# A change to a kernel

A Trainium2 kernel in raw Bass. Each change is traced through the code before it is run; then its result is given, and at the end why.

## The inputs

The reference program's inputs, by name, type and shape:

~~~text
x: float32 [16, 112, 256]
ctx_1024: float32 [16, 375, 256]
mask_Bx1xS2_ik1: int32 [16, 1, 375]
L0_xattn_Wq: float32 [256, 256]
L0_xattn_bq: float32 [256]
L0_xattn_Wk: float32 [256, 256]
L0_xattn_bk: float32 [256]
L0_xattn_Wv: float32 [256, 256]
L0_xattn_bv: float32 [256]
L0_xattn_Wo: float32 [256, 256]
L0_xattn_bo: float32 [256]
L0_xattn_g0: float32 [256]
L0_xattn_beta0: float32 [256]
L0_ffn_gate_w: float32 [256, 8]
L0_ffn_gate_b: float32 [8]
L0_ffn_rw1: float32 [8, 256, 512]
L0_ffn_rb1: float32 [8, 512]
L0_ffn_rw2: float32 [8, 256, 512]
L0_ffn_rb2: float32 [8, 512]
L0_ffn_rw3: float32 [8, 512, 256]
L0_ffn_rb3: float32 [8, 256]
L0_ffn_sw1: float32 [2, 256, 512]
L0_ffn_sb1: float32 [2, 512]
L0_ffn_sw2: float32 [2, 256, 512]
L0_ffn_sb2: float32 [2, 512]
L0_ffn_sw3: float32 [2, 512, 256]
L0_ffn_sb3: float32 [2, 256]
L1_xattn_Wq: float32 [256, 256]
L1_xattn_Wk: float32 [256, 256]
L1_xattn_Wv: float32 [256, 256]
L1_xattn_Wo: float32 [256, 256]
L1_ffn_W: float32 [256, 256]
L1_ffn_b: float32 [256]
L1_ffn_V_r: float32 [256, 32]
L1_ffn_C: float32 [256, 32]
~~~

## The kernel

This version passes the check below. Parts that the changes do not touch are left out, as marked.

~~~python
from contextlib import ExitStack
import concourse.bass as bass
from concourse import mybir
F32 = mybir.dt.float32
BF16 = mybir.dt.bfloat16
I32 = mybir.dt.int32
ALU = mybir.AluOpType
AX_X = mybir.AxisListType.X
ACT = mybir.ActivationFunctionType
P = 128
B, S, D = 16, 112, 256
K = 375
KC = 125
NKC = K // KC
KP = (NKC - 1) * KC + P
C = D // P
G = 4
NG = B // G
GS = G * S
E, SE, H = 8, 2, 512
HM = H // P
NH, HD = 16, 16
NT_E = B * S // P
REGION = B * S + P
ROWS = E * REGION + E * P
DONE = tuple((2 * (i + 1) * GS + E * (P - 1)) // P for i in range(NG))
NTILE = DONE[-1]
SEG = NG * E
# ... lines 29 to 43 left out
def first_layer(nc, ctx, stages, then, dram, x_res, xh_moe, weight1, weight2, slots, expert_row, row_base, weights, mhalf, ps, bank, ident, ones, tiles_ready, scattered, new_semaphore, pool_semaphore, block):
    def sb(name, shape, dt=F32):
        return ctx.enter_context(nc.sbuf_tensor(name, shape, dt))
# ... lines 47 to 49 left out
    (ctxT, ctxn, mask_i, drop, keep, sc, scm, probs, pT, uT, qT, xhT, xh), (wk1, wv1, cT, ka, kr, va), (sw1, sw2, sw3, gluT) = stages
    add = drop
# ... lines 52 to 82 left out
    before = sb("before", [S, S])
# ... lines 84 to 103 left out
    over = sb("over", [S, SEG, NT_E])
# ... lines 105 to 132 left out
    s.update({n: pool_semaphore(n) for n in ("mask_in0", "mask_in1")})
    NORMS = {("x", 0): 0, ("x", 1): 1, ("a", 0): 2, ("h", 0): 3, ("x", 2): 4, ("a", 1): 5, ("h", 1): 6, ("x", 3): 7,
# ... lines 135 to 191 left out
        for dst, name in ((before, "before"), (iota, "iota"), (lower, "lower"), (steps, "steps"), (tiles, "tiles"), (region, "region"), (partition, "partition")):
# ... lines 193 to 224 left out
    def _(pool):
# ... lines 226 to 244 left out
            pool.tensor_tensor(rstd[:], rstd[:], mhalf[:], ALU.pow).then_inc(s["rstd_ready"], 1)
        def add_bias(i):
            pool.wait_ge(s["sb3_ready"], 2)
            pool.wait_ge(s["xh1_ready"], (i + 1) * G)
            pool.tensor_tensor(x_res[:, i * G:(i + 1) * G, :], x_res[:, i * G:(i + 1) * G, :],
                               sb3_b[:, 0, :].unsqueeze(1).to_broadcast([S, G, D]), ALU.add).then_inc(s["sb3_added"], 1)
# ... lines 251 to 301 left out
    def _(v):
        V, done = nc.vector, s["dve"]
# ... lines 304 to 314 left out
        def normalized(what, i, dst, sign):
            v.wait_ge(s["mv_ready"], NORMS[what, i] + 1)
            v.wait_ge(s["rstd_ready"], NORMS[what, i] + 1)
            for j in range(G):
                V.tensor_scalar(dst(j), x_res[:, i * G + j, :], mv[:, j, 0:1], rstd[:, j:j + 1],
                                ALU.subtract, ALU.mult).then_inc(sign, 1)
# ... lines 321 to 469 left out
        def tiles_counted():
            V.memset(upto[:, 0, :], 0.0).then_inc(done, 1)
            v.wait_ge(done, n())
            V.tensor_tensor(over[:], counts[:].rearrange("p g e -> p (g e)").unsqueeze(2).to_broadcast([S, SEG, NT_E]),
                            steps[:].unsqueeze(1).to_broadcast([S, SEG, NT_E]), ALU.is_gt).then_inc(done, 1)
            v.wait_ge(done, n())
            V.tensor_reduce(upto[:, 1:, :].rearrange("p g e -> p (g e)"), over[:], axis=AX_X, op=ALU.add).then_inc(done, 1)
# ... lines 477 to 481 left out
            V.tensor_tensor(prod[:], lower[:].unsqueeze(1).to_broadcast([S, NG, E, E]),
                            ntile[:].unsqueeze(2).to_broadcast([S, NG, E, E]), ALU.mult).then_inc(done, 1)
# ... lines 484 to 486 left out
            V.tensor_tensor(first[:, 0:SEG].rearrange("p (g e) -> p g e", e=E), before_e[:],
                            before_g[:, 0:NG].unsqueeze(2).to_broadcast([S, NG, E]), ALU.add).then_inc(done, 1)
# ... lines 489 to 491 left out
        def segments_begun():
            v.wait_ge(done, n.now())
            V.tensor_tensor(started[:], tiles[:].unsqueeze(2).to_broadcast([S, NTILE, SEG]),
                            first[:, 1:].unsqueeze(1).to_broadcast([S, NTILE, SEG]), ALU.is_ge).then_inc(done, 1)
# ... lines 496 to 498 left out
        def experts_of_tiles():
# ... lines 500 to 510 left out
            V.tensor_copy(expert_row[:], expert_f[0:1, :]).then_inc(tiles_ready, 1)
            V.tensor_tensor(jump[:], at_first[:, 1:], at_first[:, 0:SEG], ALU.subtract).then_inc(done, 1)
            n()
        def rows_of_tiles():
            v.wait_ge(done, n.now())
            V.tensor_tensor(started[:], started[:], jump[:].unsqueeze(1).to_broadcast([S, NTILE, SEG]), ALU.mult).then_inc(done, 1)
# ... lines 517 to 526 left out
        def tiles_behind(k):
            v.wait_ge(done, n.now())
            V.tensor_tensor(behind, slot_f[:, k, :].unsqueeze(2).to_broadcast([S, B, NTILE]),
                            base_f[:].unsqueeze(1).to_broadcast([S, B, NTILE]), ALU.subtract).then_inc(done, 1)
# ... lines 531 to 581 left out
        at = n.now()
        scaled(0, at)
        at = n.now()
# ... lines 585 to 587 left out
        for i in range(1, NG):
# ... lines 589 to 624 left out
            at = n.now()
            glu(i - 1, 6)
            scaled(i, at)
            at = n.now()
# ... lines 629 to 680 left out
    def _(a):
        A = nc.scalar.activation
# ... lines 683 to 686 left out
        a.dma_start(ident[:], dram["identity"]).then_inc(s["ident_in"], 16)
        def turned_over(what, i, dst):
            for c in range(C):
                a.wait_ge(s["T_ps"], TURNS[what, i] * C + (c + 1))
                A(dst[:, c, :], bank[6 + c][:, 0:GS], ACT.Copy).then_inc(s["T_ready"], 1)
        def queries(i):
            for m in range(C):
                a.wait_ge(s["q_ps"], i * C + (m + 1))
                A(qT[:, m, :], bank[4 + m][:, 0:GS], ACT.Identity, bias=bqk[:, m:m + 1]).then_inc(s["q_ready"], 1)
        def gates_in_rows(i):
            a.wait_ge(s["lr_ps"], i + 1)
            A(lg_row[:], bank[6][0:E, 0:GS], ACT.Identity, bias=gb[:, 0:1]).then_inc(s["lr_ready"], 1)
        def exps(b):
            j = b % G
            a.wait_ge(s["max_ready"], b + 1)
            A(probs[:, b % 2, :], scm[:, b % 2, :], ACT.Exp, bias=nmx[:, j:j + 1], accum_out=rsum[:, j:j + 1]).then_inc(s["p_ready"], 1)
        def p_out(b):
# ... lines 704 to 706 left out
            A(pT[:, b % 2, :], bank[6][0:KC, 0:NKC * S], ACT.Copy).then_inc(s["pT_ready"], 1)
        def silus(i, m):
# ... lines 709 to 711 left out
            A(silu[:, m % 2, :], bank[up_in(i, m)[0]][:, 0:GS], ACT.Silu, bias=sb12[:, 0, m:m + 1]).then_inc(s["silu_ready"], 1)
        def keys(b):
# ... lines 714 to 716 left out
            A(ka[:, b % 2, 0, :, :], ps[:, 2:4, 0:KP], ACT.Copy).then_inc(s["k1_ready"], 1)
        def values(b):
# ... lines 719 to 723 left out
            A(va[0:KC, b % 2, 2, :, 0:HD], bank[hi][0:KC, 0:D].rearrange("p (h d) -> p h d", d=HD), ACT.Copy).then_inc(s["v_ready"], 1)
# ... lines 725 to 745 left out
        def gates_up(i):
            a.wait_ge(s["sub_ready"], i + 1)
            A(gates[:], gates[:], ACT.Exp).then_inc(s["exp_ready"], 1)
# ... lines 749 to 800 left out
    def _(t):
        mm = nc.tensor.matmul
# ... lines 803 to 807 left out
        def inputs_over(i):
            if i:
                t.wait_ge(s["o_read"], i * G)
            t.wait_ge(s["xh_ready"], (i + 1) * G)
            turn_over("x", i, lambda j: xh[:, j, :])
        def inputs_in(i):
            t.wait_ge(s["T_ready"], TURNS["x", i] * C + C)
# ... lines 815 to 838 left out
        def gated(i):
            t.wait_ge(s["T_ready"], TURNS["h", i] * C + C)
# ... lines 841 to 864 left out
        def o(b):
# ... lines 866 to 868 left out
            last.then_inc(s["o_ps"], 1)
        def up(i, m):
            if m == 0:
                t.wait_ge(s["shared_in"], 48)
                t.wait_ge(s["sh_read"], i * G)
                if i == 0:
                    t.wait_ge(s["v_ready"], G)
            elif i < NG - 1:
                t.wait_ge(s["glu_ready"], i * U + m)
            elif m > 1:
                t.wait_ge(s["glu_ready"], i * U + (m - 1))
            e, h = divmod(m, HM)
            for k, w in enumerate((sw1, sw2)):
                for c in range(C):
                    last = mm(bank[up_in(i, m)[k]][:, 0:GS], w[:, e, c, h * P:(h + 1) * P], x1T[:, c, :], start=c == 0, stop=c == C - 1)
            last.then_inc(s["p12_ps"], 1)
        def down(i, j):
            b = i * G + j
            if j < 2:
                t.wait_ge(s["glu_ready"], i * U + U)
            else:
                t.wait_ge(s["sh_read"], b - 1)
            for m in range(U):
                e, h = divmod(m, HM)
                last = mm(bank[j % 2][0:S, 0:D], gluT[:, m, j * S:(j + 1) * S], sw3[:, e, h, :], start=m == 0, stop=m == U - 1)
            last.then_inc(s["sh_ps"], 1)
# ... lines 895 to 913 left out
        def positions(i):
# ... lines 915 to 917 left out
            mm(bank[6][:, GE:2 * GE], ones[0:S, :], row, start=True, stop=True).then_inc(s["pos_ps"], 1)
# ... lines 919 to 937 left out
        mm(bank[5][0:S, 0:D], ones[0:1, 0:S], bo_row[:], start=False, stop=True).then_inc(s["fold_ps"], 1)
# ... lines 939 to 1054 left out
def routed_experts(nc, tensors, dram, expert_row, row_base, weights, ps, bank, ident, always, tiles_ready, scattered, new_semaphore, pool_semaphore):
# ... lines 1056 to 1062 left out
    s.update({n: pool_semaphore("c_" + n) for n in ("y_out0", "y_out1", "rb3_in0", "rb3_in1")})
    xg, yscr = dram["xg"], dram["yscr"]
    LAST = NTILE - 1
    def sync(sp):
        sp.wait_ge(tiles_ready, 2)
        sp.wait_ge(scattered, 16 * (2 * B + E))
        for n in range(NTILE):
            q = n % 2
            at = sp.value_load(row_base[0:1, n:n + 1], min_val=0, max_val=ROWS - P)
            if n >= 2:
                sp.wait_ge(s["rT_ps"], n - 1)
            sp.dma_start(rows[:, q, :], xg[bass.ds(at, P), :]).then_inc(s[f"rows_in{q}"], 16)
# ... lines 1075 to 1077 left out
            sp.dma_start(rb12[:, q, :], dram["rb12"][bass.ds(e, 1), :].to_broadcast([P, 2 * H])).then_inc(s[f"bias_in{q}"], 16)
    def gpsimd(pool, beside):
        pool.wait_ge(tiles_ready, 2)
        pool.wait_ge(scattered, 16 * (2 * B + E))
        def load_bias(n):
            e = pool.value_load(expert_row[0:1, n:n + 1], min_val=0, max_val=E - 1)
            pool.dma_start(rb3[:, n % 2, :], dram["rb3"][bass.ds(e, 1), :].to_broadcast([P, D])).then_inc(s[f"rb3_in{n % 2}"], 16)
# ... lines 1085 to 1095 left out
        V = nc.vector
# ... lines 1097 to 1119 left out
    def scalar(a, beside):
        A = nc.scalar.activation
        def rowsT_out(n):
            a.wait_ge(s["rT_ps"], n + 1)
            A(rowsT[:, n % 2, :], bank[0][:, 0:C * P], ACT.Copy).then_inc(s["rT_ready"], 1)
        def gT_out(n):
            a.wait_ge(s["gT_ps"], n + 1)
            A(gT[:, n % 2, :], bank[5], ACT.Copy).then_inc(s["gT_ready"], 1)
        def silu(n):
            a.wait_ge(s["h1_ready"], n + 1)
            A(h1[:, n % 2, :], h1[:, n % 2, :], ACT.Silu).then_inc(s["silu_ready"], 1)
# ... lines 1131 to 1139 left out
        gT_out(LAST)
    def tensor(t, beside):
        mm = nc.tensor.matmul
        def rows_T(n):
            q = n % 2
            t.wait_ge(s[f"rows_in{q}"], (n // 2 + 1) * 16)
            if n:
                t.wait_ge(s["rT_ready"], n)
# ... lines 1148 to 1156 stand in the diff
                    last = mm(bank[1 + 2 * q + k], rowsT[:, q, c * P:(c + 1) * P], w[:, e, c, :], start=c == 0, stop=c == C - 1)
                last.then_inc(s[sign], 1)
        def hidden_T(n):
            q = n % 2
            t.wait_ge(s["glu_ready"], n + 1)
# ... lines 1162 to 1170 stand in the diff
            for m in range(HM):
                last = mm(bank[6][:, 0:D], gT[:, q, m * P:(m + 1) * P], rw3[:, e, m, :], start=m == 0, stop=m == HM - 1)
            last.then_inc(s["y_ps"], 1)
# ... lines 1174 to 1196 stand in the diff
        "weights_in", "wf_ps", "wf_ready", "identb_ready", "below_ready", "scaled", "added", "mixed", "xh_ready",
# ... lines 1198 to 1204 stand in the diff
    NORMS = {("q", 0): 0, ("q", 1): 1, ("q", 2): 2, ("q", 3): 3, ("f", 0): 4, ("f", 1): 5, ("f", 2): 6, ("f", 3): 7}
    MV = 3 * NG
    TURNS = {("q", 0): 0, ("q", 1): 1, ("q", 2): 2, ("q", 3): 3, ("o", 0): 4, ("f", 0): 5, ("o", 1): 6, ("f", 1): 7,
             ("o", 2): 8, ("f", 2): 9}
# ... lines 1209 to 1214 left out
    AHEAD, LAST = slice(0, G - 1), slice(G - 1, G)
    TAIL = TN + 10 * C
    def pair_uses():
        for b in range(B - 1):
            what, i = blocks_in(b)
            ahead = [("score", b + 2, g) for g in range(8)] if b + 2 < B else [None] * 8
            uses = ahead[0:2] + [("out", b - 1) if b else None] + ahead[2:4] + [("over", what, i) if what else None]
            uses += ahead[4:7] + [("product", what, i) if what else None] + ahead[7:8]
            yield from (use for use in uses if use is not None)
    PAIR = {("score", b, g): g % 2 for b in range(2) for g in range(8)}
    PAIR.update({use: n % 2 for n, use in enumerate(pair_uses())})
    FILLED = {0: ("score", 1, 6), 1: ("score", 1, 7)}
# ... lines 1227 to 1234 stand in the diff
            return s["s_max"], use[1] * 8 + use[2] + 1
        if what == "out":
            return s["heads_ready"], (use[1] + 1) * 2
        if what == "over":
            return s["T_ready"], TN + TURNS[use[1:]] * C + C
        if use[1] == "q":
            return s["q1_ready"], (use[2] + 1) * C
# ... lines 1242 to 1247 stand in the diff
        at = ps[0:3 * NH, 7, GS:GS + S // 2] if b else ps[0:3 * NH, 0, 0:S // 2]
        return at.bitcast(BF16)
    def queries_in(b):
        i = b // G
# ... lines 1252 to 1257 left out
    def load_keys(eng, b):
        for a in range(3):
            load_key_copies(eng, b, a)
# ... lines 1261 to 1284 left out
    def sync(sp):
        def load_values(b):
            sp.dma_start(vt[:, b % 2, :, :, :].rearrange("p c h d -> p (c h d)"), vscr[b]).then_inc(s[f"v_in{b % 2}"], 16)
        def maxima(b):
            i, j = divmod(b, G)
            sp.wait_ge(s["mT_ready"], b + 1)
            sp.wait_ge(s["below_ready"], min(i, 1) + 1)
            for k in range(3):
                sp.dma_start(qst[i % 2][DEPTH + k:DEPTH + k + 1, :, j * S:(j + 1) * S], mT[k * NH:(k + 1) * NH, b % 2, :]).then_inc(s[f"mrow_in{b % 2}"], 16)
# ... lines 1294 to 1300 stand in the diff
        load_context(sp, NV + 2)
        load_values(0)
        for b in range(NV, NV + 3):
            sp.wait_ge(s["v_ps"], b + 1)
# ... lines 1305 to 1307 left out
        for b in range(B):
            if b + 1 < B:
                maxima(b + 1)
            what, i = blocks_in(b)
# ... lines 1312 to 1324 stand in the diff
        pool.wait_ge(s["pool"], n())
        pool.tensor_tensor(rstd[:, js], rstd[:, js], mhalf[:, js], ALU.pow).then_inc(s["rstd_ready"], 1)
    def gather(pool, i, j):
        b = i * G + j
# ... lines 1329 to 1350 left out
    def gpsimd(pool, n):
        def combine(i):
            for j in range(G):
                for k in range(2):
# ... lines 1355 to 1357 left out
                    pool.tensor_tensor(x_res[:, i * G + j, :], x_res[:, i * G + j, :], yg[:, j, k, :], ALU.add).then_inc(s["added"], 1)
# ... lines 1359 to 1364 left out
        pool.memset(va[:, :, :, :, HD:HD + 1], 1.0).then_inc(s["va_ready"], 1)
        pool.wait_ge(s["va_ready"], 2)
        i = NG - 1
        for j in range(G):
            pool.wait_ge(s["p_ready"], (2 * j + 2) * NKC)
            gather(pool, i, j)
        combine(i)
        rstd_of(pool, n, NORMS["q", i])
        split_queries(pool, i)
        split_rest(pool, i)
        for i in range(NG - 1):
            rstd_of(pool, n, NORMS["f", i])
# ... lines 1377 to 1385 stand in the diff
            n()
        for j in range(js.start, js.stop):
            v.wait_ge(s["dve"], n.now() - (js.stop - 1 - j))
            if j < js.stop - 1:
# ... lines 1390 to 1392 left out
    def normalized(v, i, norm, js=slice(0, G)):
        v.wait_ge(s["mv_ready"], MV + norm + 1)
        v.wait_ge(s["rstd_ready"], MV + norm + 1)
        for j in range(js.start, js.stop):
            v.tensor_scalar(xh[:, j, :], x_res[:, i * G + j, :], mv[:, j, 0:1], rstd[:, j:j + 1],
                            ALU.subtract, ALU.mult).then_inc(s["xh_ready"], 1)
    def combined(v, i, j):
        b = i * G + j
        v.wait_ge(s[f"y_in{j}"], (i + 1) * 32)
        for k, w in enumerate((weight1, weight2)):
            if k:
                v.wait_ge(s["mixed"], 2 * b + 1)
            v.scalar_tensor_tensor(x_res[:, b, :], yg[:, j, k, :], w[:, b:b + 1], x_res[:, b, :], ALU.mult, ALU.add).then_inc(s["mixed"], 1)
    def vector_beside(v, n, m):
        if m == 13:
            v.tensor_copy(identb[:], ident[:]).then_inc(s["identb_ready"], 1)
            v.wait_ge(s["wf_ps"], 1)
            v.tensor_tensor(wf[:], wf[:], bank[7].rearrange("p (c n) -> p c n", c=C), ALU.add).then_inc(s["wf_ready"], 1)
# ... lines 1411 to 1419 left out
    def vector(v, n):
        V, done = nc.vector, s["dve"]
        def maximum(b, g):
            v.wait_ge(s["s_ps"], b * 8 + (g + 1))
            p = 2 * PAIR["score", b, g]
            V.tensor_reduce(mxh[:, 2 * g:2 * g + 2], ps[0:S, p:p + 2, 0:K], axis=AX_X, op=ALU.max).then_inc(s["s_max"], 1)
        def negated_parts(b):
# ... lines 1427 to 1430 left out
            V.tensor_scalar(mparts[:, slot, 0, :], mxh[:], -1.0, None, ALU.mult).then_inc(s["m_ready"], 1)
            v.wait_ge(s["m_ready"], base + 1)
            V.scalar_tensor_tensor(mr[:, slot, :], mxh[:], -1.0, mparts[:, slot, 0, :], ALU.mult, ALU.subtract).then_inc(s["m_ready"], 1)
            v.wait_ge(s["m_ready"], base + 2)
            V.tensor_copy(mparts[:, slot, 1, :], mr[:, slot, :]).then_inc(s["m_ready"], 1)
            v.wait_ge(s["m_ready"], base + 3)
            V.tensor_tensor(mparts[:, slot, 2, :], mr[:, slot, :], mparts[:, slot, 1, :], ALU.subtract).then_inc(s["m_ready"], 1)
        def turned(b):
            if b >= 2:
                v.wait_ge(s[f"mrow_in{b % 2}"], b // 2 * 48)
            v.wait_ge(s["mT_ps"], b + 1)
# ... lines 1442 to 1448 stand in the diff
                            rec[:].unsqueeze(2).to_broadcast([S, NH, HD]), ALU.mult).then_inc(s["heads_ready"], 1)
# ... lines 1450 to 1469 stand in the diff
        for g in range(2):
            maximum(1, g)
        turned(0)
        for g in range(2, 8):
            maximum(1, g)
# ... lines 1475 to 1490 stand in the diff
            elif kind == "q":
                v.wait_ge(s["added"], 2 * G)
                mean_var(v, n, k)
# ... lines 1494 to 1525 stand in the diff
        a.wait_ge(s["q_ps"], i * C + (m + 1))
        if m == 0 and i:
            a.wait_ge(s["q3_ready"], i)
        nc.scalar.activation(qr[:, m, :], at[:, 0:GS], ACT.Copy, scale=0.25).then_inc(s["q1_ready"], 1)
    def chunk_out(a, what, i, c, at):
        a.wait_ge(s["T_ps"], TN + TURNS[what, i] * C + (c + 1))
        nc.scalar.activation(xhT[:, c, :], at[:, 0:GS], ACT.Copy).then_inc(s["T_ready"], 1)
# ... lines 1533 to 1541 left out
    def scalar_beside(a, m):
# ... lines 1543 to 1547 left out
        if 3 <= m < 6:
            dst, name = ((vrT, "vr_t"), (cfT, "cf_t"), (wf, "wf_t"))[m - 3]
            a.dma_start(dst[:], dram[name].rearrange("(c p) n -> p c n", p=P) if dst is wf else dram[name]).then_inc(s["weights_in"], 16)
        elif 6 <= m < 8:
            dst, name = ((wq1, "wq1_t"), (wo1, "wo1_t"))[m - 6]
            a.dma_start(dst[:], dram[name].rearrange("(c p) n -> p c n", p=P)).then_inc(s["weights_in"], 16)
        elif m == 8:
            a.dma_start(bf_b[:], dram["bf"].rearrange("(o n) -> o n", o=1).to_broadcast([S, D])).then_inc(s["weights_in"], 16)
# ... lines 1556 to 1561 left out
        for i, t in since(m):
# ... lines 1563 to 1568 left out
            elif t == 12:
                store_queries(a, i)
            elif t == 14 and i == 0:
                load_queries(a, 0)
    def scalar(a):
        A = nc.scalar.activation
        def late_values(b):
            lo, hi = late_banks(b)
            a.wait_ge(s["v_ps"], b + 1)
            A(va[:, b - NV, 0:2, :, 0:HD], bank[lo][0:KC, :].rearrange("p (c h d) -> p c h d", c=2, d=HD), ACT.Copy)
            A(va[:, b - NV, 2, :, 0:HD], bank[hi][0:KC, 0:D].rearrange("p (h d) -> p h d", d=HD), ACT.Copy).then_inc(s["v_ready"], 1)
# ... lines 1580 to 1592 stand in the diff
                a.wait_ge(s[f"y_in{j}"], (i + 1) * 32)
                for k, w in enumerate((weight1, weight2)):
                    A(yg[:, j, k, :], yg[:, j, k, :], ACT.Copy, scale=w[:, b:b + 1]).then_inc(s["scaled"], 1)
        def exps(b, q, ks=range(NKC)):
            for k in ks:
                a.wait_ge(s["st_ps"], (b * 4 + q) * NKC + (k + 1))
                A(pT[:, q % 2, k, :], bank[4 + k][0:KC, 0:QUAD * S], ACT.Exp).then_inc(s["p_ready"], 1)
        def keep_outputs(b):
            a.wait_ge(s["pv_ps"], b + 1)
            A(outT[:].rearrange("p q t -> p (q t)"), bank[7][:, 0:GS], ACT.Copy).then_inc(s["outT_ready"], 1)
        def load_values(b):
            a.dma_start(vt[:, b % 2, :, :, :].rearrange("p c h d -> p (c h d)"), vscr[b]).then_inc(s[f"v_in{b % 2}"], 16)
# ... lines 1605 to 1607 left out
        load_keys(a, 2)
# ... lines 1609 to 1612 left out
        load_queries(a, 1)
        late_values(NV + 3)
        late_values(NV + 4)
# ... lines 1616 to 1654 stand in the diff
    def chunk_over(t, src, c, at):
        for j in range(G):
            last = nc.tensor.transpose(at[:, j * S:(j + 1) * S], src[:, j, c * P:(c + 1) * P], ident[0:S, 0:S])
        last.then_inc(s["T_ps"], 1)
    def query_half(t, m, at):
        for c in range(C):
            last = nc.tensor.matmul(at[:, 0:GS], wq1[:, c, m * P:(m + 1) * P], xhT[:, c, :], start=c == 0, stop=c == C - 1)
        last.then_inc(s["q_ps"], 1)
    def tensor_beside(t, m, part):
        if m == 12 and part == 0:
            t.wait_ge(s["weights_in"], 16 * 6)
# ... lines 1666 to 1668 left out
        for i, tt in since(m):
            if tt == 7:
                if part == 0:
                    t.wait_ge(s["xh_ready"], (NORMS["q", i] + 1) * G)
# ... lines 1673 to 1676 left out
                else:
                    t.wait_ge(s["T_ready"], TN + TURNS["q", i] * C + 1)
                chunk_over(t, xh, part, bank[7])
            elif tt == 8:
                if part == 0:
                    t.wait_ge(s["T_ready"], TN + TURNS["q", i] * C + C)
# ... lines 1683 to 1685 left out
    def tensor(t):
        mm = nc.tensor.matmul
# ... lines 1688 to 1704 left out
        def queries(i):
            t.wait_ge(s["T_ready"], TN + TURNS["q", i] * C + C)
            for m in range(C):
                query_half(t, m, pair_bank(("product", "q", i), m))
        def project(what, i, w, sign):
            t.wait_ge(s["T_ready"], TN + TURNS[what, i] * C + C)
            for j in range(G):
                for c in range(C):
                    last = mm(o_of(PAIR["product", what, i], j), xhT[:, c, j * S:(j + 1) * S], w[:, c, :], start=c == 0, stop=c == C - 1)
                last.then_inc(s[sign], 1)
# ... lines 1715 to 1724 left out
        def arrived(b):
            t.wait_ge(s[f"k_in{b % 4}"], (b // 4 + 1) * 3 * 16)
            semaphore, value = queries_in(b)
            t.wait_ge(semaphore, value)
        def transposed(b, q, ks=range(NKC)):
            i, j = divmod(b, G)
            for k in ks:
                if b or q:
                    t.wait_ge(s["p_ready"], (b * 4 + (q - 1)) * NKC + (k + 1))
                for h in range(QUAD):
                    last = mm(bank[4 + k][:, h * S:(h + 1) * S], kst[b % 4][:, QUAD * q + h, k * KC:k * KC + P],
                              qst[i % 2][:, QUAD * q + h, j * S:(j + 1) * S], start=True, stop=True)
                last.then_inc(s["st_ps"], 1)
        def outputs(b, q):
            t.wait_ge(s["p_ready"], (b * 4 + q) * NKC + NKC)
            for k in range(NKC):
                for h in range(QUAD):
                    values = vt[0:KC, b % 2] if b < NV else va[:, b - NV]
                    last = mm(bank[7][32 * h:32 * h + HD + 1, q * S:(q + 1) * S], values[:, k, QUAD * q + h, :],
                              pT[:, q % 2, k, h * S:(h + 1) * S], start=k == 0, stop=k == NKC - 1)
            if q == 3:
                last.then_inc(s["pv_ps"], 1)
# ... lines 1747 to 1753 stand in the diff
        scores(0, 1)
        t.wait_ge(s["xh_ready"], EARLY * G)
        t.wait_ge(routed["y_ready"], NTILE)
        for c in range(C):
            chunk_over(t, xh, c, bank[7 - c])
# ... lines 1759 to 1762 left out
        t.wait_ge(s["T_ready"], TN + EARLY * C)
# ... lines 1764 to 1788 left out
        for b in range(B - 1):
            what, i = blocks_in(b)
            ahead_of = b + 2 < B
            def score(g):
# ... lines 1793 to 1798 stand in the diff
            if b < NV:
# ... lines 1800 to 1827 stand in the diff
                    t.wait_ge(s["heads_ready"], (i + 1) * G * 2)
                else:
                    t.wait_ge(s["xh_ready"], (NORMS[what, i] + 1) * G)
                turn_over(what, i, heads[:, i * G:(i + 1) * G, :] if what == "o" else xh)
# ... lines 1832 to 1840 stand in the diff
                queries(i)
            elif what == "o":
# ... lines 1843 to 1905 stand in the diff
    with ExitStack() as ctx, ExitStack() as semaphores:
        def sb(name, shape, dt=F32):
            return ctx.enter_context(nc.sbuf_tensor(name, shape, dt))
# ... lines 1909 to 1912 left out
        ps = ctx.enter_context(nc.psum_tensor("ps", [P, 8, 512], F32))
        bank = [ps[:, k, :] for k in range(8)]
        ident = sb("ident", [P, P])
        ones = sb("ones", [P, P])
        x_res = sb("x_res", [S, B, D])
# ... lines 1918 to 1921 left out
        expert_row = sb("expert_row", [1, NTILE], I32)
# ... lines 1923 to 1926 left out
        for name, shape, dt in (
                ("xg", [ROWS, D], F32), ("yscr", [NTILE * P, D], F32), ("kscr", [B, 3, P, C * KP], BF16),
                ("vscr", [B, P, NKC * NH * (HD + 1)], F32), ("qscr", [NG, 3, P, C * GS], BF16)):
            dram[name] = nc.dram_tensor(name, shape, dt, kind="Internal").ap()
        with ExitStack() as lent:
            own = named(lent, (
                ("cT_1", [P, C, KP], F32), ("cT_2", [P, C, KP], F32), ("kst_1", [P, NH, KP], BF16), ("vt", [P, 2, NKC, NH, HD + 1], F32),
# ... lines 1934 to 1940 stand in the diff
                ("ctxT", [P, G, C, KP], F32), ("ctxn", [KC, G, NKC, D], F32), ("mask_i", [S, 2, K], I32), ("drop", [S, G, K], F32),
                ("keep", [S, G, K], F32), ("sc", [S, 2, K], F32), ("scm", [S, 2, K], F32), ("probs", [S, 2, K], F32),
                ("pT", [KC, 2, NKC * S], F32), ("uT", [P, 2, C * S], F32), ("qT", [P, C, GS], F32), ("xhT", [P, C, GS], F32),
                ("xh", [S, G, D], F32)))
            named(lent, (("to_64K", [P, 336], F32),))
            projected = named(lent, (
                ("wk1", [P, C, D], F32), ("wv1", [P, C, D], F32), ("cT", [P, 3, C, KP], F32), ("ka", [P, 2, 3, C, KP], BF16),
                ("kr", [P, C, KP], F32), ("va", [P, 2, NKC, NH, HD + 1], F32)))
# ... lines 1949 to 1953 left out
        def then(first):
# ... lines 1955 to 1958 left out
            ahead = named(ctx, (
# ... lines 1960 to 1966 left out
            return experts, second_layer(nc, (own, ahead), first, routed, dram, outs["out"], x_res, weight1, weight2, slots, mhalf,
                                         ps, bank, ident, sem, sem)
        block = ctx.enter_context(nc.Block())
        first_layer(nc, lent, (attention, projected, (sw1, sw2, sw3, gluT)), then, dram, x_res, xh_moe, weight1, weight2,
                    slots, expert_row, row_base, weights, mhalf, ps, bank, ident, ones, tiles_ready, scattered, sem, sem, block)
# ... lines 1972 to 2014 left out
~~~

## The check

Each version is built for the chip and then run in the instruction-level simulator with its race detector on. The run must end, and the outputs must be finite and agree with the reference within bounds. A version can fail by a data race, a semaphore race, a deadlock, NaN or inf, wrong values, a read of memory that it has not written, or a refusal by the build. The simulator fills memory that was never written with NaN and refuses most reads of bytes that still belong to an earlier tile.

## Change 1, to the kernel above

~~~diff
--- before.py
+++ after.py
@@ -1148,9 +1148,10 @@
             for c in range(C):
                 last = nc.tensor.transpose(bank[0][:, c * P:(c + 1) * P], rows[:, q, c * P:(c + 1) * P], ident[:])
             last.then_inc(s["rT_ps"], 1)
-        def up(n):
+        def expert_of(n):
+            return t.value_load(expert_row[0:1, n:n + 1], min_val=0, max_val=E - 1)
+        def up(n, e):
             q = n % 2
-            e = t.value_load(expert_row[0:1, n:n + 1], min_val=0, max_val=E - 1)
             t.wait_ge(s["rT_ready"], n + 1)
             for k, (w, sign) in enumerate(((rw1, "p1_ps"), (rw2, "p2_ps"))):
                 for c in range(C):
@@ -1162,9 +1163,8 @@
             for m in range(HM):
                 last = nc.tensor.transpose(bank[5][:, m * P:(m + 1) * P], h2[:, q, m * P:(m + 1) * P], ident[:])
             last.then_inc(s["gT_ps"], 1)
-        def down(n):
+        def down(n, e):
             q = n % 2
-            e = t.value_load(expert_row[0:1, n:n + 1], min_val=0, max_val=E - 1)
             t.wait_ge(s["gT_ready"], n + 1)
             if n:
                 t.wait_ge(s["y_ready"], n)
@@ -1174,23 +1174,26 @@
         t.wait_ge(tiles_ready, 2)
         rows_T(0)
         rows_T(1)
-        up(0)
+        e = expert_of(0)
+        up(0, e)
         for n in range(1, NTILE):
+            ahead = expert_of(n)
             if n + 1 < NTILE:
                 rows_T(n + 1)
             hidden_T(n - 1)
-            up(n)
+            up(n, ahead)
             beside(t, n, 0)
-            down(n - 1)
+            down(n - 1, e)
             beside(t, n, 1)
+            e = ahead
         hidden_T(LAST)
-        down(LAST)
+        down(LAST, e)
     return {"sync": sync, "gpsimd": gpsimd, "vector": vector, "scalar": scalar, "tensor": tensor}, s
 def second_layer(nc, tensors, first, routed, dram, out, x_res, weight1, weight2, slots, mhalf, ps, bank, ident, new_semaphore, pool_semaphore):
     DEPTH = 3 * 2 * HD
     QUAD = 4
     yscr, kscr, vscr, qscr = (dram[n] for n in ("yscr", "kscr", "vscr", "qscr"))
-    ((cT_1, cT_2, kst_1, vt, qst_1, kst_2, kst_3, va, pT, outT, heads, res, mxh, mr, mparts, mT, rec),
+    ((cT_1, cT_2, kst_1, vt, qst_1, kst_2, kst_3, va, pT, outT, heads, xhL, mxh, mr, mparts, mT, rec),
      (wq1, wo1, wf, vrT, cfT, bf_b, identb, stat, mv, rstd, yg, xh, xhT, qa, qr, kst_0, qst_0, wv1, cT_0)) = tensors
     kst, qst, cT = (kst_0, kst_1, kst_2, kst_3), (qst_0, qst_1), (cT_1, cT_0, cT_2)
     s = {n: new_semaphore("d_" + n) for n in (
@@ -1198,7 +1201,7 @@
         "q_ps", "q1_ready", "q2_ready", "q3_ready", "q_out", "qs_in0", "qs_in1",
         "k_in0", "k_in1", "k_in2", "k_in3", "v_in0", "v_in1", "s_ps", "s_max", "m_ready", "mT_ps", "mT_ready", "clear", "ones_ready",
         "mrow_in0", "mrow_in1", "st_ps", "p_ready", "pv_ps", "outT_ready", "out_ps", "heads_ready", "o_ps", "x3_ready", "bf_added",
-        "f_ps", "res_ready", "res_out0", "res_out1", "res_out2", "res_out3")}
+        "f_ps", "fl_ps", "bl_added", "res_ready", "res_out")}
     s.update({n: pool_semaphore("d_" + n) for n in ("y_in0", "y_in1", "y_in2", "y_in3")})
     s.update({n: first[n] for n in ("mv_ready", "rstd_ready", "T_ps", "T_ready", "dve", "pool", "cT_in0", "cT_in1", "cT_in2", "wv1_in",
                                     "va_ready", "v_ps", "v_ready", "v_out0", "v_out1", "k_out0", "k_out1")})
@@ -1227,8 +1230,8 @@
     EARLIER = {}
     for use in pair_uses():
         EARLIER[use], FILLED[PAIR[use]] = FILLED[PAIR[use]], use
-    PAIR.update({("out", B - 2): 1, ("over", "f", NG - 2): 0, ("product", "f", NG - 2): 1, ("out", B - 1): 1})
-    AHEAD_PAIR = 1
+    PAIR.update({("out", B - 2): 1, ("over", "f", NG - 2): 0, ("over", "o", NG - 1): 1, ("product", "o", NG - 1): 0,
+                 ("product", "f", NG - 2): 1, ("product", "f", NG - 1): 0})
     def pair_read(use):
         what = use[0]
         if what == "score":
@@ -1242,6 +1245,9 @@
         return s["x3_ready" if use[1] == "o" else "res_ready"], (use[2] + 1) * G
     def pair_bank(use, k):
         return bank[2 * PAIR[use] + k]
+    AHEAD_BANKS = {"o": [pair_bank(("over", "o", NG - 1), c) for c in range(C)], "f": [bank[5], bank[7]]}
+    def out_bank(b):
+        return pair_bank(("out", b), 0) if b < B - 1 else bank[6]
     def o_of(pair, j):
         return bank[2 * pair + j // 2][0:S, (j % 2) * D:(j % 2 + 1) * D]
     def mT_at(b):
@@ -1294,7 +1300,7 @@
         def results(i):
             for j in range(G):
                 sp.wait_ge(s["res_ready"], i * G + (j + 1))
-                sp.dma_start(out[i * G + j], res[:, j, :]).then_inc(s[f"res_out{j}"], 16)
+                sp.dma_start(out[i * G + j], x_res[:, i * G + j, :]).then_inc(s["res_out"], 16)
         sp.wait_ge(routed["p2_ps"], NTILE)
         load_keys(sp, 1)
         load_context(sp, NV + 1)
@@ -1312,13 +1318,12 @@
             if what == "f":
                 results(i)
         results(NG - 1)
-        for j in range(G):
-            sp.wait_ge(s[f"res_out{j}"], 16 * NG)
-    def add_bias(pool, i, js=slice(0, G)):
-        pool.wait_ge(s["xh_ready"], NORMS["f", i] * G + js.stop)
+        sp.wait_ge(s["res_out"], 16 * B)
+    def add_bias(pool, i):
+        pool.wait_ge(s["xh_ready"], (NORMS["f", i] + 1) * G)
         pool.wait_ge(s["weights_in"], 16 * 6)
-        at = x_res[:, i * G + js.start:i * G + js.stop, :]
-        nc.gpsimd.tensor_tensor(at, at, bf_b[:].unsqueeze(1).to_broadcast([S, js.stop - js.start, D]), ALU.add).then_inc(s["bf_added"], 1)
+        at = x_res[:, i * G:(i + 1) * G, :]
+        nc.gpsimd.tensor_tensor(at, at, bf_b[:].unsqueeze(1).to_broadcast([S, G, D]), ALU.add).then_inc(s["bf_added"], 1)
     def rstd_of(pool, n, norm, js=slice(0, G)):
         pool.wait_ge(s["mv_ready"], MV + norm + 1)
         pool.tensor_scalar(rstd[:, js], mv[:, js, 1], EPS, None, ALU.add).then_inc(s["pool"], 1)
@@ -1377,9 +1382,7 @@
             add_bias(pool, i)
         i = NG - 1
         rstd_of(pool, n, NORMS["f", i], AHEAD)
-        add_bias(pool, i, AHEAD)
         rstd_of(pool, n, NORMS["f", i] + 1, LAST)
-        add_bias(pool, i, LAST)
     def mean_var(v, n, i, js=slice(0, G)):
         for j in range(js.start, js.stop):
             v.bn_stats(stat[:, j, :], x_res[:, i * G + j, :]).then_inc(s["dve"], 1)
@@ -1442,7 +1445,7 @@
             V.tensor_copy(mT[:, b % 2, :], mT_at(b)).then_inc(s["mT_ready"], 1)
         def finish(b):
             v.wait_ge(s["out_ps"], b + 1)
-            out_ps = pair_bank(("out", b), 0)[0:S, :].rearrange("p (h d) -> p h d", d=32)
+            out_ps = out_bank(b)[0:S, :].rearrange("p (h d) -> p h d", d=32)
             V.reciprocal(rec[:].unsqueeze(2), out_ps[:, :, HD:HD + 1]).then_inc(s["heads_ready"], 1)
             v.wait_ge(s["heads_ready"], b * 2 + 1)
             V.tensor_tensor(heads[:, b, :].rearrange("p (h d) -> p h d", d=HD), out_ps[:, :, 0:HD],
@@ -1450,20 +1453,27 @@
         def part_of(what, i, j):
             if i < NG - 1:
                 return o_of(PAIR["product", what, i], j), 2 * (j // 2) + 2
-            return (o_of(AHEAD_PAIR, j), min(2 * (j // 2) + 2, G - 1)) if j < G - 1 else (bank[4][0:S, 0:D], G)
+            return (o_of(PAIR["product", what, i], j), min(2 * (j // 2) + 2, G - 1)) if j < G - 1 else (bank[4][0:S, 0:D], G)
         def attended(i, js=slice(0, G)):
             for j in range(js.start, js.stop):
                 at, count = part_of("o", i, j)
                 v.wait_ge(s["o_ps"], i * G + count)
                 V.tensor_tensor(x_res[:, i * G + j, :], at, x_res[:, i * G + j, :], ALU.add).then_inc(s["x3_ready"], 1)
+        def bias_added(js):
+            at = x_res[:, (NG - 1) * G + js.start:(NG - 1) * G + js.stop, :]
+            V.tensor_tensor(at, at, bf_b[:].unsqueeze(1).to_broadcast([S, js.stop - js.start, D]), ALU.add).then_inc(s["bl_added"], 1)
         def results(i, js=slice(0, G)):
-            v.wait_ge(s["bf_added"], i + 1 + (i == NG - 1 and js == LAST))
+            if i < NG - 1:
+                v.wait_ge(s["bf_added"], i + 1)
+            else:
+                v.wait_ge(s["bl_added"], 1 + (js == LAST))
             for j in range(js.start, js.stop):
                 at, count = part_of("f", i, j)
-                v.wait_ge(s["f_ps"], i * G + count)
-                if i:
-                    v.wait_ge(s[f"res_out{j}"], i * 16)
-                V.tensor_tensor(res[:, j, :], at, x_res[:, i * G + j, :], ALU.add).then_inc(s["res_ready"], 1)
+                if i < NG - 1:
+                    v.wait_ge(s["f_ps"], i * G + count)
+                else:
+                    v.wait_ge(s["fl_ps"], count)
+                V.tensor_tensor(x_res[:, i * G + j, :], at, x_res[:, i * G + j, :], ALU.add).then_inc(s["res_ready"], 1)
         for g in range(8):
             maximum(0, g)
         negated_parts(0)
@@ -1475,16 +1485,14 @@
         negated_parts(1)
         v.wait_ge(s["v_ready"], B)
         V.memset(bank[7][:], 0.0).then_inc(s["clear"], 1)
-        for b in range(B):
+        for b in range(B - 1):
             what, i = blocks_in(b)
             kind, k = NORMALIZED.get(b, (None, None))
             ahead_of = b + 2 < B
             if ahead_of:
                 maximum(b + 2, 0)
-            if b + 1 < B:
-                turned(b + 1)
-            if ahead_of:
                 maximum(b + 2, 1)
+            turned(b + 1)
             if kind == "f":
                 v.wait_ge(s["x3_ready"], k * G + G)
                 mean_var(v, n, k)
@@ -1494,32 +1502,35 @@
             if b:
                 finish(b - 1)
             if ahead_of:
-                for g in range(2, 7):
+                for g in range(2, 5):
                     maximum(b + 2, g)
+            if kind is not None:
+                normalized(v, k, NORMS[kind, k])
+            if ahead_of:
+                maximum(b + 2, 5)
+                maximum(b + 2, 6)
             if what == "o":
-                attended(i, AHEAD)
+                attended(i)
             elif what == "f":
-                results(i, AHEAD)
+                results(i)
             if ahead_of:
                 maximum(b + 2, 7)
-            if kind is not None:
-                normalized(v, k, NORMS[kind, k])
-            if what == "o":
-                attended(i, LAST)
-            elif what == "f":
-                results(i, LAST)
-            if ahead_of:
                 negated_parts(b + 2)
+        finish(B - 2)
         i = NG - 1
         attended(i, AHEAD)
         v.wait_ge(s["x3_ready"], i * G + AHEAD.stop)
         mean_var(v, n, i, AHEAD)
+        finish(B - 1)
         normalized(v, i, NORMS["f", i], AHEAD)
-        finish(B - 1)
+        bias_added(AHEAD)
         attended(i, LAST)
         v.wait_ge(s["x3_ready"], i * G + LAST.stop)
         mean_var(v, n, i, LAST)
+        results(i - 1, slice(0, 2))
         normalized(v, i, NORMS["f", i] + 1, LAST)
+        bias_added(LAST)
+        results(i - 1, slice(2, G))
         results(i, AHEAD)
         results(i, LAST)
     def query_out(a, i, m, at):
@@ -1580,13 +1591,13 @@
         def turned_over(what, i):
             for c in range(C):
                 chunk_out(a, what, i, c, pair_bank(("over", what, i), c))
-        def ahead_turned(k):
+        def ahead_turned(k, banks):
             for c in range(C):
                 a.wait_ge(s["T_ps"], TAIL + k + c + 1)
-                A(xhT[:, c, 0:AHEAD.stop * S], bank[c][:, 0:AHEAD.stop * S], ACT.Copy).then_inc(s["T_ready"], 1)
+                A(xhL[:, c, 0:AHEAD.stop * S], banks[c][:, 0:AHEAD.stop * S], ACT.Copy).then_inc(s["T_ready"], 1)
         def last_turned(k):
             a.wait_ge(s["T_ps"], TAIL + k + 1)
-            A(xhT[:, :, AHEAD.stop * S:GS], bank[5][:, 0:C * S].rearrange("p (c t) -> p c t", c=C), ACT.Copy).then_inc(s["T_ready"], 1)
+            A(xhL[:, :, AHEAD.stop * S:GS], bank[6][:, 0:C * S].rearrange("p (c t) -> p c t", c=C), ACT.Copy).then_inc(s["T_ready"], 1)
         def scaled(i, js):
             for j in js:
                 b = i * G + j
@@ -1616,39 +1627,43 @@
         load_keys(a, 3)
         late_values(NV + 5)
         store_queries(a, EARLY - 1)
-        for b in range(B):
+        for b in range(B - 1):
             what, i = blocks_in(b)
-            exps(b, 0, range(1))
+            exps(b, 0, range(2))
             if b:
                 keep_outputs(b - 1)
                 if b + 1 < NV:
                     load_values(b + 1)
-            exps(b, 0, range(1, NKC))
+            exps(b, 0, range(2, NKC))
             if b == G + 2:
                 store_queries(a, NG - 1)
             exps(b, 1)
             if b in (G, 2 * G):
                 load_queries(a, b // G + 1)
-            if b == B - 1:
+            exps(b, 2, range(1))
+            if what is not None:
                 turned_over(what, i)
-                exps(b, 2)
-                ahead_turned(0)
-            else:
-                exps(b, 2, range(1))
-                if what is not None:
-                    turned_over(what, i)
-                exps(b, 2, range(1, NKC))
-            exps(b, 3)
-            if b + 4 < B:
-                load_keys(a, b + 4)
+            exps(b, 2, range(1, NKC))
+            exps(b, 3, range(1))
             if what == "q":
                 for m in range(C):
                     query_out(a, i, m, pair_bank(("product", what, i), m))
+            exps(b, 3, range(1, NKC))
+            if b + 4 < B:
+                load_keys(a, b + 4)
             if 2 <= b < 4:
                 scaled(NG - 1, range(2 * (b - 2), 2 * (b - 2) + 2))
-        keep_outputs(B - 1)
+        b = B - 1
+        keep_outputs(b - 1)
+        exps(b, 0)
+        turned_over("f", NG - 2)
+        exps(b, 1)
+        ahead_turned(0, AHEAD_BANKS["o"])
+        exps(b, 2)
+        exps(b, 3)
+        keep_outputs(b)
         last_turned(2)
-        ahead_turned(3)
+        ahead_turned(3, AHEAD_BANKS["f"])
         last_turned(5)
     def late_banks(b):
         return (6, 7) if b % 2 else (4, 5)
@@ -1747,7 +1762,7 @@
         def outputs_T(b):
             t.wait_ge(s["outT_ready"], b + 1)
             for q in range(QUAD):
-                last = nc.tensor.transpose(pair_bank(("out", b), 0)[0:S, q * P:(q + 1) * P], outT[:, q, :], ident[:])
+                last = nc.tensor.transpose(out_bank(b)[0:S, q * P:(q + 1) * P], outT[:, q, :], ident[:])
             last.then_inc(s["out_ps"], 1)
         arrived(0)
         scores(0, 0)
@@ -1793,6 +1808,9 @@
                 if ahead_of:
                     t.wait_ge(*pair_read(EARLIER["score", b + 2, g]))
                     scores(b + 2, g)
+            if ahead_of:
+                arrived(b + 2)
+            score(0)
             t.wait_ge(s[f"mrow_in{b % 2}"], (b // 2 + 1) * 48)
             if b < 4:
                 t.wait_ge(s["ones_ready"], b + 1)
@@ -1800,28 +1818,24 @@
                 t.wait_ge(s[f"v_in{b % 2}"], (b // 2 + 1) * 16)
             elif b == NV:
                 t.wait_ge(s["va_ready"], 2)
-            transposed(b, 0, range(1))
+            transposed(b, 0, range(2))
             if b:
                 outputs(b - 1, 3)
-            if ahead_of:
-                arrived(b + 2)
-            score(0)
-            transposed(b, 0, range(1, NKC))
             score(1)
+            transposed(b, 0, range(2, NKC))
+            transposed(b, 1, range(2))
             if b:
                 t.wait_ge(s["outT_ready"], b)
             maxima_T(b + 1)
-            transposed(b, 1, range(2))
             if b:
                 t.wait_ge(*pair_read(EARLIER["out", b - 1]))
                 outputs_T(b - 1)
+            transposed(b, 1, range(2, NKC))
+            score(2)
             t.wait_ge(s["mT_ready"], b + 2)
             outputs(b, 0)
-            score(2)
-            transposed(b, 1, range(2, NKC))
-            transposed(b, 2, range(1))
             score(3)
-            transposed(b, 2, range(1, NKC))
+            transposed(b, 2, range(2))
             if what is not None:
                 t.wait_ge(*pair_read(EARLIER["over", what, i]))
                 if what == "o":
@@ -1832,9 +1846,10 @@
             score(4)
             outputs(b, 1)
             score(5)
-            transposed(b, 3, range(2))
+            transposed(b, 2, range(2, NKC))
+            transposed(b, 3, range(1))
             score(6)
-            transposed(b, 3, range(2, NKC))
+            transposed(b, 3, range(1, 2))
             if what is not None:
                 t.wait_ge(*pair_read(EARLIER["product", what, i]))
             if what == "q":
@@ -1843,63 +1858,70 @@
                 project("o", i, wo1, "o_ps")
             elif what == "f":
                 project("f", i, wf, "f_ps")
+            transposed(b, 3, range(2, NKC))
             score(7)
             outputs(b, 2)
-        def ahead_over(src):
+        def ahead_over(src, banks):
             for c in range(C):
                 for j in range(AHEAD.stop):
-                    last = nc.tensor.transpose(bank[c][:, j * S:(j + 1) * S], src[:, j, c * P:(c + 1) * P], ident[0:S, 0:S])
+                    last = nc.tensor.transpose(banks[c][:, j * S:(j + 1) * S], src[:, j, c * P:(c + 1) * P], ident[0:S, 0:S])
                 last.then_inc(s["T_ps"], 1)
         def last_over(src):
             for c in range(C):
-                last = nc.tensor.transpose(bank[5][:, c * S:(c + 1) * S], src[:, LAST.start, c * P:(c + 1) * P], ident[0:S, 0:S])
+                last = nc.tensor.transpose(bank[6][:, c * S:(c + 1) * S], src[:, LAST.start, c * P:(c + 1) * P], ident[0:S, 0:S])
             last.then_inc(s["T_ps"], 1)
-        def project_part(js, w, sign):
+        def project_part(what, js, w):
             for j in range(js.start, js.stop):
-                at = o_of(AHEAD_PAIR, j) if js == AHEAD else bank[4][0:S, 0:D]
+                at = o_of(PAIR["product", what, NG - 1], j) if j < LAST.start else bank[4][0:S, 0:D]
                 for c in range(C):
-                    last = mm(at, xhT[:, c, j * S:(j + 1) * S], w[:, c, :], start=c == 0, stop=c == C - 1)
-                last.then_inc(s[sign], 1)
+                    last = mm(at, xhL[:, c, j * S:(j + 1) * S], w[:, c, :], start=c == 0, stop=c == C - 1)
+                last.then_inc(s["o_ps" if what == "o" else "fl_ps"], 1)
+        def project_one(i, j):
+            for c in range(C):
+                last = mm(o_of(PAIR["product", "f", i], j), xhT[:, c, j * S:(j + 1) * S], wf[:, c, :], start=c == 0, stop=c == C - 1)
+            last.then_inc(s["f_ps"], 1)
         b, i = B - 1, NG - 1
         last_heads = heads[:, i * G:(i + 1) * G, :]
+        outputs(b - 1, 3)
         t.wait_ge(s[f"mrow_in{b % 2}"], (b // 2 + 1) * 48)
         transposed(b, 0)
-        outputs(b - 1, 3)
-        transposed(b, 1)
         t.wait_ge(s["s_max"], B * 8)
         t.wait_ge(s["x3_ready"], i * G)
         t.wait_ge(s["heads_ready"], (b - 1) * 2)
         outputs_T(b - 1)
         t.wait_ge(s["xh_ready"], (NORMS["f", i - 1] + 1) * G)
         turn_over("f", i - 1, xh)
+        transposed(b, 1)
         outputs(b, 0)
         t.wait_ge(s["heads_ready"], b * 2)
-        project("f", i - 1, wf, "f_ps")
+        ahead_over(last_heads, AHEAD_BANKS["o"])
         transposed(b, 2)
-        ahead_over(last_heads)
         outputs(b, 1)
         t.wait_ge(s["T_ready"], TAIL + C)
-        t.wait_ge(s["res_ready"], i * G)
-        project_part(AHEAD, wo1, "o_ps")
+        project_part("o", slice(0, 1), wo1)
         transposed(b, 3)
+        project_part("o", slice(1, AHEAD.stop), wo1)
         outputs(b, 2)
         outputs(b, 3)
-        t.wait_ge(s["x3_ready"], i * G + 2)
+        project_one(i - 1, 0)
         outputs_T(b)
+        project_one(i - 1, 1)
+        project_one(i - 1, 2)
         t.wait_ge(s["heads_ready"], B * 2)
         last_over(last_heads)
+        t.wait_ge(s["xh_ready"], NORMS["f", i] * G + AHEAD.stop)
+        ahead_over(xh, AHEAD_BANKS["f"])
         t.wait_ge(s["T_ready"], TAIL + C + 1)
-        project_part(LAST, wo1, "o_ps")
-        t.wait_ge(s["xh_ready"], NORMS["f", i] * G + AHEAD.stop)
-        ahead_over(xh)
+        project_part("o", LAST, wo1)
         t.wait_ge(s["T_ready"], TAIL + 2 * C + 1)
         t.wait_ge(s["x3_ready"], i * G + AHEAD.stop)
-        project_part(AHEAD, wf, "f_ps")
+        project_part("f", slice(0, AHEAD.stop), wf)
+        project_one(i - 1, 3)
         t.wait_ge(s["xh_ready"], (NORMS["f", i] + 1) * G)
         last_over(xh)
         t.wait_ge(s["T_ready"], TAIL + 2 * C + 2)
         t.wait_ge(s["x3_ready"], NG * G)
-        project_part(LAST, wf, "f_ps")
+        project_part("f", LAST, wf)
     return {"sync": sync, "gpsimd": gpsimd, "vector": vector, "scalar": scalar, "tensor": tensor, "gpsimd_beside": gpsimd_beside,
             "vector_beside": vector_beside, "scalar_beside": scalar_beside, "tensor_beside": tensor_beside}
 def build_program(nc, dram, outs):
@@ -1934,7 +1956,7 @@
                 ("qst_1", [P, NH, GS], BF16), ("kst_2", [P, NH, KP], BF16), ("kst_3", [P, NH, KP], BF16),
                 ("d_va", [KC, B - NV, NKC, NH, HD + 1], F32),
                 ("d_pT", [KC, 2, NKC, GS], F32), ("outT", [P, 4, S], F32),
-                ("heads", [S, B, D], F32), ("res", [S, G, D], F32), ("mxh", [S, NH], F32), ("mr", [S, 2, NH], F32),
+                ("heads", [S, B, D], F32), ("xhL", [P, C, GS], F32), ("mxh", [S, NH], F32), ("mr", [S, 2, NH], F32),
                 ("mparts", [S, 2, 3, NH], BF16), ("mT", [3 * NH, 2, S], BF16), ("rec", [S, NH], F32)))
         with ExitStack() as lent:
             attention = named(lent, (
~~~

### Trace

1. Hunks in order.
   - Routed PE: one `expert_of(n)` load per tile, handed to `up` and `down`.
   - Second layer: `res` becomes `xhL` ([P,C,GS] F32, 3584 B in place of 4096 B).
   - Semaphores: `res_out0..3` become `fl_ps`, `bl_added`, `res_out`.
   - PAIR: new entries, plus `AHEAD_BANKS` (o: banks 2,3; f: banks 5,7) and `out_bank(15)` = bank 6.
   - SP: stores straight from `x_res`, with one final wait of 16*16=256.
   - Pool: no bias add for i=3.
   - DVE: results in place, loop over 15 blocks, `normalized` moved before `attended`/`results`, new tail with `bias_added`.
   - ACT: exps regrouped, loop over 15 blocks, new tail.
   - PE: score(0), transposes and products regrouped, new tail.

2. Expert loads. `expert_of(0)` follows `t.wait_ge(tiles_ready, 2)`. In trip n=1, `ahead` is tile 1, `up(1, ahead)` and `down(0, e)`, then `e = ahead`. At the end `down(LAST, e)` holds tile LAST. Two values are live at once, and each index matches the old one. Register allocation is not printed and nothing here contradicts it.

3. Allocation. `xhL` sits where `res` sat and is 512 B smaller, so only `mxh`…`rec` move, downwards. It is written first by `ahead_turned` (columns 0:336) and `last_turned` (336:448), before `project_part` reads those columns under T_ready. No unwritten column is read.

4. Stores. `results` writes x_res[b] and raises `res_ready`; SP waits `i * G + (j + 1)` before each store. DVE order is groups 0, 1, 2 (two halves), 3, so the count maps to the right rows. Does any later writer touch those rows? Pool's bias for i<3 precedes via `bf_added`, and group 3's bias and results are written by DVE. `res_out` is waited once, at the full 256, which sixteen stores of 16 alone can reach; this respects the Trainium skill's page DMA: Bandwidth & Descriptors, where only the full count means completion.

5. Does the earlier `normalized` overwrite xh while PE still reads it? A collision needs a block whose `what` is f or q together with a `kind`. The schedule's defining lines are left out, but TURNS orders q3,o0,f0,o1,f1,o2,f2. Kind f_k waits for x3_ready k*G+G at the block's start, so o_k was turned in an earlier block, and f_{k-1} and q3 earlier still. The o_ps waits in `attended(k)` then put those transposes in the past. The overlap cannot arise.

6. Loop pT and score banks, a middle block b.
   - PE: score 0, transposed(b,0) k0-1, outputs(b-1,3), score 1, (b,0) k2, (b,1) k0-1. ACT: exps(b,0) k0-1, keep_outputs(b-1), k2. (b,1) k0-1 need only exps k0-1, so no cycle.
   - exps(b,1) overwrites pT slot 1, last read by outputs(b-1,3), which precedes transposed(b,1) on PE; MATMULs complete in program order by the skill's TensorE page. outputs(b,0) precedes (b,2), and outputs(b,1) precedes (b,3), so both slots hold.
   - Bank 7: `outT_ready` b precedes maxima_T, and mT_ready b+2 precedes outputs(b,0).
   - DVE now runs max(b+2,1) before `turned(b+1)`; PE issues score 1 before maxima_T. Score 3 waits on the out read, and `finish(b-1)` precedes max 2. Score 7 needs score 6 read, and max 6 precedes `attended`. No cycle.
   - q block: ACT does exps(b,3) k0, then query_out. PE's (b,3) k1 needs exps(b,2) k1, already done, so the product is reached.
   - b=0: scores(2,0) waits s_max for ("score",1,6), which lies after turned(0) in DVE order, so bank 0's maxima are read.

7. Tail, PE first half. outputs_T(14) uses bank 2 after s_max 128, x3_ready 12, heads_ready 28: all earlier pair readers are past. turn_over f2 fills banks 0,1; ACT empties them into xhT. heads_ready 30 frees bank 2, and `ahead_over` fills banks 2,3. ACT order (exps 0, f2 out, exps 1, ahead, exps 2) matches PE order. After T_ready TAIL+2, o rows 0-2 go to banks 0,1: f2's read is finished, since TAIL is below that count. project_one(2,0) into bank 2 is likewise after ACT's read.

8. Could PE write a bank that DVE reads? `attended` j=0,1 wait o_ps 14, both bank 0 rows; j=2 waits 15 for bank 1. f2 rows 0,1 wait f_ps 10, both bank 2 rows; rows 2,3 wait 12, both bank 3 rows. fl_ps 2, 3, 4 treat banks 0, 1, 4 the same way. Product f AHEAD waits x3_ready 15, and LAST in bank 4 waits 16. The separate `fl_ps` matters, because fl rows come before project_one(2,3).

9. Banks 5,6,7. outputs_T(15) writes bank 6 after outputs(15,3) waited the last p_ready. last_over follows heads_ready 32. ahead_over(xh) enters bank 7 after outT_ready 16, and bank 5 was read by exps. The second last_over follows T_ready TAIL+5, beyond TAIL+3, at which ACT read bank 6. T_ps: ahead +1,+2, last +3, ahead +4,+5, last +6; ACT waits those numbers. Overwriting xhL follows the corresponding PE reads through T_ps.

10. Tail deadlock. DVE: finish(14), attended AHEAD, mean_var, finish(15), normalized AHEAD, attended LAST, results(2, 0:2), normalized LAST, results(2, 2:4). finish(15) needs out_ps 16, which needs only ACT. PE's xh_ready 31 comes from normalized AHEAD; its o LAST feeds attended LAST; project_one(2,3) comes before PE's wait for xh_ready 32. Pool's rstd needs mv_ready only, after add_bias(2) at xh_ready 28. Everything proceeds.

11. `bias_added` reads bf_b without waiting weights_in. Is it loaded? Pool's `add_bias` waits 96 (six loads), and DVE waited for `bf_added` in results(0) and results(1) earlier, so the load is ordered. Its x_res input is covered by the x3_ready 15 and 16 waits. It overwrites rows that `normalized` read just before on DVE; the skill's PSUM page gives VectorE a strict FIFO queue, and its VectorE page has an instruction start only when the pipe empties, with the visibility warning being about read-after-write. That read-after-write, bias to results, is closed by `bl_added`. Both SBUF inputs start at partition 0.

12. Weighing: no fault is established. The riskiest access is the in-place x_res traffic with reused banks 2 and 6, closed by `f_ps`, `heads_ready` B*2 and T_ready TAIL+3/+5. Residual doubt is in the unseen schedule and register lines. The forecast is that the version passes.

Verdict before the run: it passes the check (chance of passing: 85 in 100).

### Result

The version failed with a data race.

~~~text
RaceCondition: Single-core race (core 0)
WRITE(x_res) without proper synchronization with prior op READ(x_res) which is DVE instruction #1086, but this WRITE is only synchronized with DVE instructions through #1084.
Prior Instruction I-4891 : DVE TensorScalarPtr wait:S[rstd_ready]>=20 out=[dt.float32@d_xh_set:[[1024, 112], [1, 256]]] in=[dt.float32@x_res_set+3072:[[4096, 112], [1, 256]], dt.float32@d_mv_set:[[8, 112], [1, 1]], dt.float32@d_rstd_set:[[4, 112], [1, 1]]] op0=AluOpType.subtract reverse0=False op1=AluOpType.mult reverse1=False apply_transpose=False is_tensor_scalar_addr=False is_scalar_tensor_tensor=False is_tensor_tensor_scan=False negate_second_output=False  update:S[d_xh_ready]++1
Current Instruction I-4894 : DVE TensorTensor out=[dt.float32@x_res_set+3072:[[4096, 112], [1, 768]]] in=[dt.float32@x_res_set+3072:[[4096, 112], [1, 768]], dt.float32@bf_b_set:[[256, 112], [0, 3], [1, 256]]] op=AluOpType.add  update:S[d_bl_added]++1
~~~

## Trying a fix

DVE #1086 (I-4891) is the j=0 subtraction of `normalized(v, i, NORMS["f", i], AHEAD)`: it reads x_res row 12 (+3072) and raises `xh_ready`. I-4894, two instructions past j=2, is `bias_added(AHEAD)`, rewriting rows 12 to 14 while ordered only behind #1084. The change moved group 3's bias from Pool's `add_bias`, which waited on `xh_ready`, to `bias_added`, which waits on nothing. Step 11 wrongly took DVE queue order as enough for this write after read. The repair needs the normalization's own count: 7*4+3=31 for AHEAD and 7*4+4=32 for LAST, that is `NORMS["f", NG - 1] * G + js.stop`. Placed inside `bias_added`, one wait also mends the same slip on row 15. `results(2)` is covered through `bf_added` 3, behind Pool's wait for 28.

~~~diff
--- before.py
+++ after.py
@@ -1461,4 +1461,5 @@
                 V.tensor_tensor(x_res[:, i * G + j, :], at, x_res[:, i * G + j, :], ALU.add).then_inc(s["x3_ready"], 1)
         def bias_added(js):
+            v.wait_ge(s["xh_ready"], NORMS["f", NG - 1] * G + js.stop)
             at = x_res[:, (NG - 1) * G + js.start:(NG - 1) * G + js.stop, :]
             V.tensor_tensor(at, at, bf_b[:].unsqueeze(1).to_broadcast([S, js.stop - js.start, D]), ALU.add).then_inc(s["bl_added"], 1)
~~~

Each bias write now follows the completion of every `normalized` read of its rows. The counts 31 and 32 are raised by earlier DVE instructions, so no deadlock arises, and no space is added. The `bl_added` waits then close the path to `results`. The remaining risk is a later access that the first race hid: the reuse of banks 2 and 6, `xhL`, or the shared `res_out`. Recounting their waits finds none open, so passing is likely. Chance of passing: 85 in 100.

The patched version passed the check.

The pass shows that the `xh_ready` wait in `bias_added` clears the reported race, and that the check finds no other fault after it; the patched version was not run on a chip. The first try's "two instructions past j=2" is wrong: j=2 is I-4893, so I-4894 is the next instruction. No run tested the row 15 wait alone.

## Why change 1 failed

The rule behind the message is that a Vector write over bytes that an earlier Vector instruction reads needs a semaphore wait that covers that read, directly or through a chain of other waits, or an explicit drain; the race detector does not count queue order.

Before the change, the lines were protected by `pool.wait_ge(s["xh_ready"], NORMS["f", i] * G + js.stop)` in `add_bias`.

Harm on a chip was not tested: the run shows the detector's finding, for a write after a read, and no wrong value.

The trace in hindsight. Step 11 went wrong. It reached the exact pair, "It overwrites rows that `normalized` read just before on DVE", and closed it with FIFO order and "an instruction start only when the pipe empties". The skill's VectorE page also says that a next op that is not held starts earlier, and that the drain is no data-visibility fence. A warning measured on read-after-write was taken as clearance for write-after-read, without asking what the race detector accepts as order. Step 12's "no fault is established" and its forecast rest on that, and it looked for the riskiest `x_res` accesses in the wrong place.

The printed diff gave the sign: the removed Pool calls `add_bias(pool, i, AHEAD)` and `add_bias(pool, i, LAST)` carried the waits on `xh_ready` and `weights_in`. Step 1 recorded the removal as "no bias add for i=3", and no later step asked after the first of them; step 11 took up only `weights_in`.

Step 11's argument for `bf_b` holds by the printed chain through `bf_added`, and the patched version passes without a further wait there. Step 10's list of the DVE tail leaves out both `bias_added` calls, though that does not change its deadlock answer.

To carry over. When an in-place update moves from one engine onto the engine that reads the same rows just before, check that everything the old block's waits ordered is still ordered, by the same wait or by another chain: here the race detector does not count Vector queue order as ordering a write after a read.
